# A change to a kernel

A Trainium2 kernel in raw Bass. Each change is traced through the code before it is run; then its result is given, and at the end why.

## The inputs

From the reference program:

~~~python
kernel_name = 'mk_decoder_postln_d1_seqx_r8_24f122'
~~~

The reference program's inputs, by name, type and shape:

~~~text
x: float32 [16, 128, 256]
ctx_512: float32 [16, 128, 64]
L0_attn_Wqkv_w: float32 [288, 256]
L0_attn_Wqkv_b: float32 [288]
L0_attn_out_w: float32 [256, 256]
L0_attn_out_b: float32 [256]
L0_ffn_gate_w: float32 [256, 8]
L0_ffn_base_gate_up: float32 [256, 1024]
L0_ffn_base_down: float32 [512, 256]
L0_ffn_expert_gate_up: float32 [8, 256, 1024]
L0_ffn_expert_down: float32 [8, 512, 256]
~~~

## The kernel

This version passes the check below. Parts that the changes do not touch are left out, as marked.

~~~python
from contextlib import ExitStack
import numpy as np
import concourse.bass as bass
from concourse import mybir
F32 = mybir.dt.float32
F32R = mybir.dt.float32r
BF16 = mybir.dt.bfloat16
ALU = mybir.AluOpType
ACT = mybir.ActivationFunctionType
AX = mybir.AxisListType
B, S, D = 16, 128, 256
HEADS, HD = 16, 16
XKV, XG, XD = 8, 4, 8
INNER, EXPERTS = 512, 8
P = 128
QKV = D + 2 * HD
# ... lines 17 to 22 left out
TILES = GROUP // P
# ... lines 24 to 26 left out
PE_ORDER = [
    ("s_proj", 0, 1), ("c_max", 2, 0), ("s_main", 0, 2), ("s_turn", 0, 3), ("c_max", 3, 0), ("s_res", 0, 1),
    ("c_sum", 1, -1), ("s_main", 1, 2), ("c_shift", 0, 0), ("c_sum", 2, -1), ("s_max", 0, 3), ("c_sum", 3, -1),
    ("c_main", 0, 0), ("c_out", 0, -1), ("s_sum", 0, 2), ("c_main", 1, 0), ("c_out", 1, -1), ("s_max", 1, 3),
    ("c_turn", 0, 1), ("c_main", 2, 0), ("s_out", 0, 2), ("c_max", 0, 1), ("s_qkv", 0, 4), ("s_sum", 1, 2),
# ... lines 32 to 55 stand in the diff
]
DELTAS = [d for order in (PE_ORDER, ACT_ORDER, DVE_ORDER, POOL_ORDER, SP_ORDER) for _, _, d in order]
FIRST_STEP, LAST_STEP = -max(DELTAS), B - 1 - min(DELTAS)
# ... lines 59 to 61 left out
SCORE_USE = {"s_max": ("s_max_read", 2), "s_main": ("s_exp", 2), "c_max": ("c_max_read", 4), "c_main": ("c_exp", 4)}
PROB_USE = {"s_exp": ("s_summed", 2), "c_exp": ("c_summed", 4)}
SUM_USE = {"s_sum": ("s_sum_read", 2), "c_sum": ("c_sum_read", 2)}
MISC_USE = {
# ... lines 66 to 77 stand in the diff
        self.off, self.i, self.stride = off, i, stride
    def at(self, per, plus=0):
        v = per * self.off + plus
# ... lines 81 to 84 left out
    def odd(self):
# ... lines 86 to 89 left out
def wait(eng, sem, seq, per=1, upto=None):
    assert seq.i is None or seq.exists
    if seq.exists:
        eng.wait_ge(sem, seq.at(per, per if upto is None else upto))
class Ring:
# ... lines 95 to 99 left out
    def slot(self, stage, unit, seq, part=0):
        n = self._at(stage, unit, part)
        return ((seq.off - self.uses[n][3]) * len(self.uses) + n) % self.slots
    def wait_free(self, eng, sems, stage, unit, seq, part=0):
        n = self._at(stage, unit, part)
        at = (seq.off - self.uses[n][3]) * len(self.uses) + n
        while True:
# ... lines 107 to 113 left out
            if before.exists:
                eng.wait_ge(sems[name], before.at(per, upto))
                return
def rings():
    score, prob, summed, misc = [], [], [], []
    for stage, unit, delta in ACT_ORDER:
# ... lines 120 to 122 left out
    for stage, unit, delta in PE_ORDER:
# ... lines 124 to 129 left out
        for part, (name, per, upto) in enumerate(MISC_USE.get(stage, [])):
            misc.append((stage, unit, part, delta, name, per, unit + 1 if upto is None else upto))
    return Ring(2, score), Ring(4, prob), Ring(2, summed), Ring(2, misc)
def decoder_layer(nc, x, xT, ctx, ctxT, wqkvT, bqkv, woT, bo, gate_w, base_gu, base_down, exp_gu, exp_down, consts, out):
    with ExitStack() as both:
        def sb(name, shape, dt=F32, scope=both):
            return scope.enter_context(nc.sbuf_tensor(name, shape, dt))
# ... lines 137 to 152 left out
def load_net(eng, net, raw_gu, raw_down, loaded, gu, down):
    g = gu if net is None else gu[bass.ds(net, 1)].squeeze(0) if not isinstance(net, int) else gu[net]
    d = down if net is None else down[bass.ds(net, 1)].squeeze(0) if not isinstance(net, int) else down[net]
    eng.dma_start(raw_gu[:], g.rearrange("(k p) n -> p k n", p=P)).then_inc(loaded, 16)
    eng.dma_start(raw_down[:], d.rearrange("(k p) n -> p k n", p=P)).then_inc(loaded, 16)
def attention(nc, x, xT, ctx, ctxT, wqkvT, bqkv, woT, bo, consts, stream, ident, eps, base_gu, base_down,
# ... lines 159 to 161 left out
    score_ring, prob_ring, sum_ring, misc_ring = rings()
    with ExitStack() as scope:
        def sb(name, shape, dt=F32):
            return scope.enter_context(nc.sbuf_tensor(name, shape, dt))
        def two(name, shape, dt=F32):
            return [sb(f"{name}{p}", shape, dt) for p in range(2)]
        scores = scope.enter_context(nc.psum_tensor("scores", [P, 2, 1024], F32))
        sums = scope.enter_context(nc.psum_tensor("sums", [P, 2, 512], F32))
        misc = scope.enter_context(nc.psum_tensor("misc", [P, 2, 512], F32))
# ... lines 171 to 175 left out
        raw_wqkv, raw_wo = sb("raw_wqkv", [P, 2, QKV]), sb("raw_wo", [P, 2, D])
        wqkv_hi, wqkv_lo = sb("wqkv_hi", [P, 2, QKV], F32R), sb("wqkv_lo", [P, 2, QKV], F32R)
        wo_hi, wo_lo = sb("wo_hi", [P, 2, D], F32R), sb("wo_lo", [P, 2, D], F32R)
        b_qkv, b_o = sb("b_qkv", [P, QKV]), sb("b_o", [P, D])
        xT_in, x_in = two("xT_in", [P, 2, S]), two("x_in", [P, D])
        ctxT_in, ctx_in = two("ctxT_in", [96, 2, S]), two("ctx_in", [P, XKV * XD])
        xT_hi, xT_lo = two("xT_hi", [P, 2, S], F32R), two("xT_lo", [P, 2, S], F32R)
        x_bias = two("x_bias", [P, D])
        qkv = sb("qkv", [P, QKV])
# ... lines 185 to 195 stand in the diff
        rows_c = sb("rows_c", [P, 8, 96], F32R)
# ... lines 197 to 219 stand in the diff
        x_loaded = [scope.enter_context(nc.semaphore(f"x_loaded{p}")) for p in range(2)]
        ctx_loaded = [scope.enter_context(nc.semaphore(f"ctx_loaded{p}")) for p in range(2)]
        wo_loaded = scope.enter_context(nc.semaphore("wo_loaded"))
        def f32(ap):
            return ap.bitcast(F32)
        def run(eng, order, stages):
            def step(s, i=None):
                for stage, unit, delta in order:
                    seq = Seq(s + delta, i, UNROLL)
                    if seq.exists:
                        stages[stage](seq, unit)
            for s in range(FIRST_STEP, LOOP_FROM):
                step(s)
            with eng.Fori(0, LOOP_STEPS // UNROLL) as i:
                for u in range(UNROLL):
                    step(LOOP_FROM + u, i)
            for s in range(LOOP_FROM + LOOP_STEPS, LAST_STEP + 1):
                step(s)
# ... lines 238 to 255 stand in the diff
            sp.dma_start(raw_wqkv[:], wqkvT.rearrange("(k p) n -> p k n", p=P)).then_inc(sem["weights_loaded"], 16)
            sp.dma_start(cst[:], consts[:, 0:CONST_COLS - EXPERTS]).then_inc(sem["consts_loaded"], 16)
            sp.dma_start(b_qkv[:], bqkv.partition_broadcast(P)).then_inc(sem["weights_loaded"], 16)
# ... lines 259 to 261 left out
            def load_xT(seq, unit):
                tokens = bass.ds(seq.at(S), S)
                wait(sp, sem["xT_split"], seq.back(2))
                sp.dma_start(xT_in[seq.odd][:], xT.rearrange("(k p) t -> p k t", p=P)[:, :, tokens])\
                    .then_inc(xT_loaded[seq.odd], 16)
                if seq.i is None and seq.off == 0:
                    load_wo()
            def load_x(seq, unit):
                tokens = bass.ds(seq.at(S), S)
                wait(sp, sem["x_biased"], seq.back(2))
                sp.dma_start(x_in[seq.odd][:], x[tokens, :]).then_inc(x_loaded[seq.odd], 16)
            def load_ctx(seq, unit):
                tokens = bass.ds(seq.at(S), S)
                wait(sp, sem["ctx_k_lo"], seq.back(2))
                wait(sp, sem["ctx_v_set"], seq.back(2))
                sp.dma_start(ctxT_in[seq.odd][:], ctxT[:, :, tokens]).then_inc(ctx_loaded[seq.odd], 16)
                sp.dma_start(ctx_in[seq.odd][:], ctx[tokens, :]).then_inc(ctx_loaded[seq.odd], 16)
# ... lines 279 to 281 left out
                    sp.dma_start(raw_gate[:], gate_w.rearrange("(k p) n -> p k n", p=P)).then_inc(sem["gate_loaded"], 16)
                    sp.dma_start(descending[:], consts[:, CONST_COLS - EXPERTS:]).then_inc(sem["gate_loaded"], 16)
            run(sp, SP_ORDER, dict(load_xT=load_xT, load_x=load_x, load_ctx=load_ctx, load_base=load_base))
# ... lines 285 to 297 stand in the diff
                wait(pool, sem["xT_hi_set"], seq)
                pool.tensor_tensor(xT_lo[p][:], xT_in[p][:], f32(xT_hi[p][:]), ALU.subtract).then_inc(sem["xT_split"], 1)
# ... lines 300 to 309 stand in the diff
                if seq.i is None and seq.off == 0:
# ... lines 311 to 320 stand in the diff
                wait(pool, sem["c_main_full"], seq.back(2), 4)
                for a in range(2):
                    ins = pool.tensor_tensor(
# ... lines 324 to 335 stand in the diff
                k = seq.off % 2
                hi, lo, raw = ((gu_hi0[:, k, :], gu_lo0[:, k, :], raw_gu0[:, k, :]) if seq.off < 2 else
                               (down_hi0[:, 2 * k:2 * k + 2], down_lo0[:, 2 * k:2 * k + 2], raw_down0[:, 2 * k:2 * k + 2]))
                pool.wait_ge(raw_loaded[0], 32)
                pool.tensor_scalar(hi, raw, 1.0, None, ALU.mult).then_inc(sem["net0_hi"], 1)
                pool.wait_ge(sem["net0_hi"], seq.off + 1)
                low = pool.tensor_tensor(lo, raw, f32(hi), ALU.subtract)
                if k:
                    low.then_inc(gu_split if seq.off < 2 else down_split, 1)
                if seq.off == 3:
                    pool.wait_ge(sem["gate_loaded"], 32)
# ... lines 347 to 353 stand in the diff
                p = seq.odd
                wait_loaded(act, ctx_loaded, seq, 2)
                wait(act, sem["ctx_k_set"], seq.back(1))
                act.copy(k_split[:], ctxT_in[p][:]).then_inc(sem["ctx_k_hi"], 1)
            def c_values(seq, unit):
                p = seq.odd
# ... lines 360 to 366 stand in the diff
                wait(act, sem["s_qkv_full"], seq.back(2))
                act.copy(xT_hi[p][:], xT_in[p][:]).then_inc(sem["xT_hi_set"], 1)
                if seq.i is None and seq.off == 0:
                    act.wait_ge(wo_loaded, 32)
                    act.copy(wo_hi[:], raw_wo[:]).then_inc(sem["w_hi"], 1)
            def s_rows(seq, unit):
                p = seq.odd
                wait(act, sem["s_qkv_read"], seq)
                wait(act, sem["s_k_full"], seq.back(1))
                wait(act, sem["s_summed"], seq.back(2), 2)
                q = qkv[:, 0:D].rearrange("p (n c) -> p n c", c=32)
# ... lines 378 to 380 left out
                act.copy(v_s[p][:, :, 0:HD], qkv[:, D + HD:QKV].unsqueeze(1).broadcast_to([P, 2, HD])).then_inc(sem["s_rows_hi"], 1)
            def s_turn(seq, unit):
                wait(act, sem["s_main_full"], seq.back(2), 2)
                for u in range(2):
                    n = misc_ring.slot("s_turn", 0, seq, u)
                    wait(act, sem["s_q_full"], seq, 2, u + 1)
                    act.copy(q_s[seq.odd][0:96, 4 * u:4 * u + 4, :], misc[0:96, n, :].rearrange("p (n t) -> p n t", n=4))\
                        .then_inc(sem["s_q_read"], 1)
            def exp_unit(stage, scores_stage, unit, seq, per, scale, full, exped):
                n, m = score_ring.slot(scores_stage, unit, seq), prob_ring.slot(stage, unit, seq)
                wait(act, sem[full], seq, per, unit + 1)
                prob_ring.wait_free(act, sem, stage, unit, seq)
                act.activation(prob[:, m, :], scores[:, n, :], ACT.Exp, scale=scale).then_inc(sem[exped], 1)
            def s_exp(seq, unit):
# ... lines 395 to 404 stand in the diff
                wait(act, sem["s_out_full"], seq.back(1), 2, unit + 1)
                act.copy(sumT_s[:, unit, :], sums[:, n, :]).then_inc(sem["s_sum_read"], 1)
            def c_read(seq, a):
                n = sum_ring.slot("c_sum", 2 * a, seq)
                wait(act, sem["c_summed"], seq, 4, 2 * a + 2)
                wait(act, sem["c_out_full"], seq.back(1), 2, a + 1)
                act.copy(sumT_c[:, a, :], sums[:, n, :]).then_inc(sem["c_sum_read"], 1)
            def s_proj(seq, unit):
                n = misc_ring.slot("s_proj", 0, seq)
                wait(act, sem["s_ctx_full"], seq)
                wait(act, sem["s_res_full"], seq.back(1))
                act.copy(ctxT_hi[:], misc[:, n, 0:2 * S].rearrange("p (k t) -> p k t", k=2)).then_inc(sem["s_ctx_hi"], 1)
            def log(k, seq):
                wait(act, sem[f"{k}_mv"], seq)
                wait(act, sem[f"{k}_rsqrt0"], seq.back(1))
                act.activation(norm[k]["ln"][:], norm[k]["mv"][:, 1:2], ACT.Ln, bias=eps[:]).then_inc(sem[f"{k}_ln"], 1)
# ... lines 421 to 424 left out
            def s_log(seq, unit):
                log("s", seq)
            def s_rsqrt(seq, unit):
                rsqrt("s", seq)
            def c_log(seq, unit):
                log("c", seq)
            def c_rsqrt(seq, unit):
                rsqrt("c", seq)
            def c_rows(seq, unit):
                wait(act, sem["x1_set"], seq)
                wait(act, sem["c_q_full"], seq.back(1), 2)
# ... lines 436 to 440 left out
                ins.then_inc(sem["c_rows_hi"], 1)
            def c_turn(seq, unit):
                wait(act, sem["c_main_full"], seq.back(2), 4)
                for u in range(2):
                    n = misc_ring.slot("c_turn", 0, seq, u)
                    wait(act, sem["c_q_full"], seq, 2, u + 1)
                    act.copy(q_c[seq.odd][0:96, 4 * u:4 * u + 4, :], misc[0:96, n, :].rearrange("p (n t) -> p n t", n=4))\
                        .then_inc(sem["c_q_read"], 1)
            act.preload_act_table_set("natural_log_exp_and_others")
            act.wait_ge(sem["weights_loaded"], 32)
# ... lines 451 to 459 stand in the diff
            dve.memset(eps[:], EPS).then_inc(sem["tables"], 1)
            dve.wait_ge(sem["consts_loaded"], 16)
            dve.tensor_copy(ident_r[:], cst[:, 0:P]).then_inc(sem["tables"], 1)
            dve.wait_ge(sem["w_hi"], 1)
            dve.tensor_tensor(wqkv_lo[:], raw_wqkv[:], f32(wqkv_hi[:]), ALU.subtract).then_inc(sem["w_split"], 1)
            dve.tensor_copy(ident[:], cst[:, 0:P])
            dve.tensor_copy(ident_b[:], cst[:, 0:P])
            dve.tensor_copy(mask_qk[:], cst[:, P:2 * P].unsqueeze(1).broadcast_to([P, 4, P]))
            dve.tensor_copy(mask_kq[:], cst[:, 2 * P:3 * P].unsqueeze(1).broadcast_to([P, 4, P]))
            for p in range(2):
                dve.tensor_copy(k_s[p][96:128], blk_s[96:128].unsqueeze(2).broadcast_to([32, 2, S]))
                for a in range(2):
                    ins = dve.tensor_copy(k_c[p][96:128, a], blk_c[96:128].unsqueeze(2).broadcast_to([32, 4, S]))
            ins.then_inc(sem["tables"], 1)
            def s_bias(seq, unit):
                n = misc_ring.slot("s_qkv", 0, seq)
                wait(dve, sem["s_qkv_full"], seq)
# ... lines 477 to 491 stand in the diff
                wait(dve, sem["s_main_full"], seq.back(2), 2)
                dve.tensor_tensor(k_s[seq.odd][0:96], misc[0:96, n, 0:S].unsqueeze(1).broadcast_to([96, 2, S]),
                                  blk_s[0:96].unsqueeze(2).broadcast_to([96, 2, S]), ALU.mult).then_inc(sem["s_k_read"], 1)
            def row_max(stage, unit, seq, per, full, read, out_, shifted):
                n = score_ring.slot(stage, unit, seq)
# ... lines 497 to 499 left out
                dve.tensor_reduce(out_[:, 8 * unit:8 * unit + 8], scores[:, n, :].rearrange("p (h k) -> p h k", k=S),
                                  AX.X, ALU.max).then_inc(sem[read], 1)
            def s_max(seq, unit):
                row_max("s_max", unit, seq, 2, "s_max_full", "s_max_read", max_s, "s_shift_full")
            def c_max(seq, unit):
                row_max("c_max", unit, seq, 4, "c_max_full", "c_max_read", max_c, "c_shift_full")
            def shift_rows(stage, seq, q, neg, full, read):
                n = misc_ring.slot(stage, 0, seq)
                wait(dve, sem[full], seq)
                dve.tensor_tensor(q[seq.odd][96:128], misc[0:32, n, 0:S].unsqueeze(1).broadcast_to([32, 8, S]),
                                  neg.unsqueeze(2).broadcast_to([32, 8, S]), ALU.mult).then_inc(sem[read], 1)
            def s_shift(seq, unit):
                shift_rows("s_shift", seq, q_s, neg_s, "s_shift_full", "s_shift_read")
            def c_shift(seq, unit):
                shift_rows("c_shift", seq, q_c, neg_c, "c_shift_full", "c_shift_read")
            def s_den(seq, b):
                n = misc_ring.slot("s_out", b, seq)
# ... lines 517 to 533 stand in the diff
                dve.tensor_tensor(ctxT_lo[:], misc[:, n, 0:2 * S].rearrange("p (k t) -> p k t", k=2), f32(ctxT_hi[:]),
                                  ALU.subtract).then_inc(sem["s_ctx_read"], 1)
            def s_res(seq, unit):
                n = misc_ring.slot("s_res", 0, seq)
                wait(dve, sem["s_res_full"], seq)
                wait(dve, sem["x_biased"], seq)
                wait(dve, sem["x1_set"], seq.back(2))
                dve.tensor_tensor(pre1[seq.odd][:], misc[:, n, 0:D], x_bias[seq.odd][:], ALU.add).then_inc(sem["s_res_read"], 1)
            def s_stats(seq, unit):
                wait(dve, sem["s_res_read"], seq)
                stats("s", seq, pre1[seq.odd])
            def c_stats(seq, unit):
                wait(dve, sem["c_res"], seq)
# ... lines 547 to 552 left out
            def c_aggr(seq, unit):
# ... lines 554 to 561 left out
            def newton(k, seq, unit):
                r, t, mv, done = norm[k]["r"], norm[k]["t"], norm[k]["mv"], sem[f"{k}_newton"]
                if unit == 0:
                    wait(dve, sem[f"{k}_rsqrt0"], seq)
                    wait(dve, sem["x1_set" if k == "s" else "x2_set"], seq.back(1))
                    dve.tensor_scalar(t[:, 0:1], mv[:, 1:2], EPS, r[:], ALU.add, ALU.mult).then_inc(done, 1)
                elif unit == 1:
                    wait(dve, done, seq, 3, 1)
                    dve.tensor_scalar(t[:, 1:2], t[:, 0:1], r[:], -0.5, ALU.mult, ALU.mult).then_inc(done, 1)
                else:
                    wait(dve, done, seq, 3, 2)
                    dve.scalar_tensor_tensor(t[:, 2:3], t[:, 1:2], 1.5, r[:], ALU.add, ALU.mult).then_inc(done, 1)
# ... lines 574 to 577 left out
            def s_ln(seq, unit):
                wait(dve, sem["s_newton"], seq, 3)
                if seq.i is not None or seq.off >= UNROLL:
                    wait(dve, sem["c_res"], seq.back(UNROLL))
                dve.tensor_scalar(x1[seq.off % UNROLL][:], pre1[seq.odd][:], norm["s"]["mv"][:, 0:1], norm["s"]["t"][:, 2:3],
                                  ALU.subtract, ALU.mult).then_inc(sem["x1_set"], 1)
            def c_keys(seq, unit):
                p = seq.odd
                wait(dve, sem["ctx_k_hi"], seq)
                dve.tensor_tensor(k_split[64:96], ctxT_in[p][64:96], f32(k_split[64:96]), ALU.subtract).then_inc(sem["ctx_k_lo"], 1)
            def c_rows(seq, unit):
                wait(dve, sem["c_rows_hi"], seq)
                for a in range(2):
                    ins = dve.tensor_tensor(
                        rows_c[:, 4 * a:4 * a + 4, 32:64].rearrange("p g (j d) -> p g j d", j=4),
                        x1[seq.off % UNROLL][:, P * a:P * a + P].rearrange("p (j g d) -> p g j d", j=4, g=4),
                        f32(rows_c[:, 4 * a:4 * a + 4, 0:32]).rearrange("p g (j d) -> p g j d", j=4), ALU.subtract)
                ins.then_inc(sem["c_rows_lo"], 1)
            def c_den(seq, a):
                n = misc_ring.slot("c_out", a, seq)
# ... lines 598 to 610 stand in the diff
                wait(dve, sem["c_ctx"], seq, 2)
                wait(dve, sem["x1_set"], seq)
                wait(dve, sem["x2_set"], seq.back(2))
                dve.tensor_tensor(pre2[seq.odd][:], ctx_c[:], x1[seq.off % UNROLL][:], ALU.add).then_inc(sem["c_res"], 1)
            def c_ln(seq, unit):
                wait(dve, sem["c_newton"], seq, 3)
                dve.tensor_scalar(stream[:, bass.ds(seq.at(1), 1), :].squeeze(1), pre2[seq.odd][:], norm["c"]["mv"][:, 0:1],
# ... lines 618 to 624 stand in the diff
        @block.tensor
        def _(pe):
            def three(out_, a_hi, a_lo, w_hi, w_lo, first, last):
# ... lines 628 to 630 left out
            def s_qkv(seq, unit):
                p, n = seq.odd, misc_ring.slot("s_qkv", 0, seq)
                wait(pe, sem["xT_split"], seq)
                misc_ring.wait_free(pe, sem, "s_qkv", 0, seq)
                for k in range(2):
                    mm = three(misc[:, n, 0:QKV], xT_hi[p][:, k, :], xT_lo[p][:, k, :], wqkv_hi[:, k, :], wqkv_lo[:, k, :],
                               k == 0, k == 1)
                mm.then_inc(sem["s_qkv_full"], 1)
            def s_turn(seq, unit):
                wait(pe, sem["s_rows_lo"], seq)
                if seq.i is None and seq.off == 0:
                    pe.wait_ge(sem["tables"], 3)
                for u in range(2):
                    n = misc_ring.slot("s_turn", 0, seq, u)
                    misc_ring.wait_free(pe, sem, "s_turn", 0, seq, u)
                    for j in range(4):
                        mm = pe.transpose(misc[0:96, n, S * j:S * j + S].bitcast(F32R), rows_s[:, 4 * u + j, :], ident_r[:])
                    mm.then_inc(sem["s_q_full"], 1)
                n = misc_ring.slot("s_turn", 0, seq, 2)
                misc_ring.wait_free(pe, sem, "s_turn", 0, seq, 2)
                pe.transpose(misc[0:96, n, 0:S].bitcast(F32R), rows_s[:, 8, :], ident_r[:]).then_inc(sem["s_k_full"], 1)
            def s_max(seq, unit):
# ... lines 653 to 655 left out
                score_ring.wait_free(pe, sem, "s_max", unit, seq)
                for bank in range(2):
                    at = 512 * bank
                    pe.matmul(scores[:, n, at:at + 512], ident_b[:], mask_qk[:], start=True, stop=False)
                    for v in range(2):
                        mm = pe.matmul(scores[:, n, at + 256 * v:at + 256 * v + 256], q_s[p][0:96, 4 * unit + 2 * bank + v, :],
                                       k_s[p][0:96], start=False, stop=(v == 1))
                mm.then_inc(sem["s_max_full"], 1)
            def shift(stage, seq, maxima, read, per, full):
                n = misc_ring.slot(stage, 0, seq)
                wait(pe, sem[read], seq, per)
                misc_ring.wait_free(pe, sem, stage, 0, seq)
                pe.transpose(misc[0:32, n, 0:S], maxima[:], ident[:]).then_inc(sem[full], 1)
            def s_shift(seq, unit):
                shift("s_shift", seq, max_s, "s_max_read", 2, "s_shift_full")
            def c_shift(seq, unit):
                shift("c_shift", seq, max_c, "c_max_read", 4, "c_shift_full")
            def s_main(seq, b):
                p, n = seq.odd, score_ring.slot("s_main", b, seq)
                wait(pe, sem["s_shift_read"], seq)
                score_ring.wait_free(pe, sem, "s_main", b, seq)
                for bank in range(2):
                    at = 512 * bank
                    pe.matmul(scores[:, n, at:at + 512], ident_b[:], mask_kq[:], start=True, stop=False)
                    mm = pe.matmul(scores[:, n, at:at + 512], k_s[p][:, b, :], q_s[p][:, 4 * bank:4 * bank + 4, :],
                                   start=False, stop=True)
# ... lines 682 to 694 stand in the diff
                wait(pe, sem[read], seq, 2, unit + 1)
                misc_ring.wait_free(pe, sem, stage, unit, seq)
                for j in range(4):
                    mm = pe.transpose(misc[:, n, S * j:S * j + S], source[:, unit, S * j:S * j + S], ident[:])
                mm.then_inc(sem[full], 1)
            def s_out(seq, b):
                turn_sums("s_out", seq, b, sumT_s, "s_sum_read", "s_out_full")
            def c_out(seq, a):
                turn_sums("c_out", seq, a, sumT_c, "c_sum_read", "c_out_full")
            def s_proj(seq, unit):
                n = misc_ring.slot("s_proj", 0, seq)
                wait(pe, sem["s_ctx"], seq, 2)
                misc_ring.wait_free(pe, sem, "s_proj", 0, seq)
                for k in range(2):
                    mm = pe.transpose(misc[:, n, S * k:S * k + S], ctx_s[seq.odd][:, P * k:P * k + P], ident[:])
                mm.then_inc(sem["s_ctx_full"], 1)
            def s_res(seq, unit):
                n = misc_ring.slot("s_res", 0, seq)
                wait(pe, sem["s_ctx_read"], seq)
                if seq.i is None and seq.off == 0:
                    pe.wait_ge(sem["wo_split"], 1)
                misc_ring.wait_free(pe, sem, "s_res", 0, seq)
                for k in range(2):
                    mm = three(misc[:, n, 0:D], ctxT_hi[:, k, :], ctxT_lo[:, k, :], wo_hi[:, k, :], wo_lo[:, k, :],
                               k == 0, k == 1)
                mm.then_inc(sem["s_res_full"], 1)
            def c_turn(seq, unit):
                wait(pe, sem["c_rows_lo"], seq)
                for u in range(2):
                    n = misc_ring.slot("c_turn", 0, seq, u)
                    misc_ring.wait_free(pe, sem, "c_turn", 0, seq, u)
                    for j in range(4):
                        mm = pe.transpose(misc[0:96, n, S * j:S * j + S].bitcast(F32R), rows_c[:, 4 * u + j, :], ident_r[:])
                    mm.then_inc(sem["c_q_full"], 1)
            def c_max(seq, unit):
                p, n = seq.odd, score_ring.slot("c_max", unit, seq)
                wait(pe, sem["c_q_read"], seq, 2, unit // 2 + 1)
                wait(pe, sem["ctx_k_set"], seq)
                score_ring.wait_free(pe, sem, "c_max", unit, seq)
                for v in range(2):
                    mm = pe.matmul(scores[:, n, 512 * v:512 * v + 512], q_c[p][0:96, 2 * unit + v, :],
                                   k_c[p][0:96, unit // 2], start=True, stop=True)
                mm.then_inc(sem["c_max_full"], 1)
            def c_main(seq, unit):
                p, n, a = seq.odd, score_ring.slot("c_main", unit, seq), unit // 2
                wait(pe, sem["c_shift_read"], seq)
                score_ring.wait_free(pe, sem, "c_main", unit, seq)
                for v in range(2):
                    mm = pe.matmul(scores[:, n, 512 * v:512 * v + 512], k_c[p][:, a, 2 * (unit % 2) + v, :],
                                   q_c[p][:, 4 * a:4 * a + 4, :], start=True, stop=True)
                mm.then_inc(sem["c_main_full"], 1)
# ... lines 746 to 760 stand in the diff
                         s_proj=s_proj, s_res=s_res, c_turn=c_turn, c_max=c_max, c_shift=c_shift, c_main=c_main,
                         c_sum=c_sum, c_out=c_out))
def experts(nc, exp_gu, exp_down, stream, ident, eps, router, weights0, out):
    raw_gate, gate_hi, gate_lo, descending = router
    raw_gu0, raw_down0, gu_hi0, gu_lo0, down_hi0, down_lo0, raw_loaded, gu_split, down_split = weights0
    with ExitStack() as scope:
        def sb(name, shape, dt=F32):
            return scope.enter_context(nc.sbuf_tensor(name, shape, dt))
        inner = scope.enter_context(nc.psum_tensor("inner", [P, 4, 512], F32))
# ... lines 770 to 791 left out
        sem = {n: scope.enter_context(nc.semaphore("b_" + n)) for n in names}
        def f32(ap):
            return ap.bitcast(F32)
        def run(eng, net):
            net(Seq(0))
            with eng.Fori(0, EXPERTS // 2 - 1) as i:
                net(Seq(1, i))
                net(Seq(2, i))
            net(Seq(EXPERTS - 1))
            net(Seq(EXPERTS))
        def upto(eng, s, seq, per, plus):
            if seq.i is not None or per * seq.off + plus > 0:
                eng.wait_ge(s, seq.at(per, plus))
# ... lines 805 to 825 left out
        def _(pool):
            def split_next(seq, k):
# ... lines 828 to 834 left out
                pool.tensor_tensor(hi, raw, zeros[:, 0:1024] if k < 2 else zeros[:, 0:1024].rearrange("p (a b) -> p a b", b=D),
                                   ALU.add).then_inc(sem["w_hi"], 1)
# ... lines 837 to 840 left out
            def net(seq, last=False):
                for g in range(GROUPS):
                    for c in range(4):
                        upto(pool, sem["hidden_hi_set"], seq, 16, 4 * g + c + 1)
                        upto(pool, sem["y_full"], seq, 8, 2 * g - 2)
                        pool.tensor_tensor(hidden_lo[g % 2][:, c], hidden[g % 2][:, c], f32(hidden_hi[g % 2][:, c]),
                                           ALU.subtract).then_inc(sem["hidden_lo_set"], 1)
# ... lines 848 to 856 left out
        def _(act):
            def stream_high(g):
                act.wait_ge(sem["sT_full"], g + 1)
                act.copy(sT_hi[:, :, GROUP * g:GROUP * g + GROUP], y[:, g % 2]).then_inc(sem["sT_hi_set"], 1)
# ... lines 861 to 876 left out
            def high(seq, g, c):
                upto(act, sem["hidden_set"], seq, 16, 4 * g + c + 1)
                upto(act, sem["y_full"], seq, 8, 2 * g - 2)
                act.copy(hidden_hi[g % 2][:, c], hidden[g % 2][:, c]).then_inc(sem["hidden_hi_set"], 1)
# ... lines 881 to 997 left out
        def _(pe):
            def turn_stream(g):
# ... lines 1000 to 1002 left out
                for k in range(2):
                    for t in range(TILES):
                        mm = pe.transpose(y[:, g % 2, k, P * t:P * t + P], stream[:, TILES * g + t, P * k:P * k + P], ident[:])
                mm.then_inc(sem["sT_full"], 1)
            def router_logits(g):
# ... lines 1008 to 1010 left out
                for k in range(2):
                    pe.matmul(o, gate_hi[:, k, :], sT_hi[:, k, cols], start=(k == 0), stop=False)
                    pe.matmul(o, gate_lo[:, k, :], sT_hi[:, k, cols], start=False, stop=False)
                    mm = pe.matmul(o, gate_hi[:, k, :], sT_lo[:, k, cols], start=False, stop=(k == 1))
                mm.then_inc(sem["logits_full"], 1)
            def turn_logits():
                pe.wait_ge(sem["logits_read"], GROUPS)
                pe.wait_ge(sem["y_read"], 4)
                for t in range(B):
                    mm = pe.transpose(y[:, 1, 0, EXPERTS * t:EXPERTS * t + EXPERTS], logitsT[:, P * t:P * t + P],
# ... lines 1021 to 1024 left out
            def inner_products(seq, g):
# ... lines 1026 to 1029 left out
                for c in range(4):
                    upto(pe, sem["hidden_set"], seq, 16, 4 * g + c - 1)
                    for half in range(2):
                        bank = 2 * (c % 2) + half
                        at = slice(INNER * half + P * c, INNER * half + P * c + P)
                        for k in range(2):
                            pe.matmul(inner[:, bank, :], gu_hi[p][:, k, at], sT_hi[:, k, cols], start=(k == 0), stop=False)
                            pe.matmul(inner[:, bank, :], gu_hi[p][:, k, at], sT_lo[:, k, cols], start=False, stop=False)
                            mm = pe.matmul(inner[:, bank, :], gu_lo[p][:, k, at], sT_hi[:, k, cols], start=False, stop=(k == 1))
# ... lines 1039 to 1041 left out
            def outer_products(seq, g):
# ... lines 1043 to 1046 left out
                for bank in range(2):
# ... lines 1048 to 1050 left out
                    for v in range(2):
                        t = 2 * bank + v
                        for c in range(4):
# ... lines 1054 to 1058 left out
                            mm = pe.matmul(o, h_lo, down_hi[p][:, c, :], start=False, stop=(c == 3))
# ... lines 1060 to 1110 left out
~~~

## The check

Each version is built for the chip and then run in the instruction-level simulator with its race detector on. The run must end, and the outputs must be finite and agree with the reference within bounds. A version can fail by a data race, a semaphore race, a deadlock, NaN or inf, wrong values, a read of memory that it has not written, or a refusal by the build. The simulator fills memory that was never written with NaN and refuses most reads of bytes that still belong to an earlier tile.

## Change 1, to the kernel above

~~~diff
--- before.py
+++ after.py
@@ -32,24 +32,23 @@
     ("s_shift", 0, 3), ("c_main", 3, 0), ("s_out", 1, 2), ("c_max", 1, 1), ("c_sum", 0, 0),
 ]
 ACT_ORDER = [
-    ("s_proj", 0, 1), ("c_high", 2, -1), ("c_keys", 0, 1), ("s_turn", 0, 3), ("s_exp", 0, 2), ("c_log", 0, -2),
-    ("s_high", 0, 2), ("s_split", 0, 4), ("c_read", 0, -1), ("c_rsqrt", 0, -2), ("s_exp", 1, 2), ("s_log", 0, 1),
-    ("s_rsqrt", 0, 1), ("s_high", 1, 2), ("c_read", 1, -1), ("c_rows", 0, 1), ("c_exp", 0, 0), ("s_read", 0, 2),
-    ("c_exp", 1, 0), ("c_turn", 0, 1), ("c_high", 0, 0), ("c_exp", 2, 0), ("c_values", 0, 1), ("s_read", 1, 2),
-    ("c_high", 1, 0), ("c_exp", 3, 0), ("s_rows", 0, 4),
+    ("s_proj", 0, 1), ("c_keys", 0, 1), ("s_turn", 0, 3), ("s_exp", 0, 2), ("c_log", 0, -2),
+    ("s_split", 0, 4), ("c_read", 0, -1), ("c_rsqrt", 0, -2), ("s_exp", 1, 2), ("s_log", 0, 1),
+    ("s_rsqrt", 0, 1), ("c_read", 1, -1), ("c_rows", 0, 1), ("c_exp", 0, 0), ("s_read", 0, 2),
+    ("c_exp", 1, 0), ("c_turn", 0, 1), ("c_exp", 2, 0), ("c_values", 0, 1), ("s_read", 1, 2),
+    ("c_exp", 3, 0), ("s_rows", 0, 4),
 ]
 DVE_ORDER = [
-    ("s_den", 1, 1), ("s_out", 0, 1), ("s_out", 1, 1), ("c_max", 1, 0), ("s_rows", 0, 3), ("s_proj", 0, 1),
-    ("c_max", 2, 0), ("c_aggr", 0, -2), ("c_keys", 0, 1), ("c_high", 3, -1), ("s_turn", 0, 3), ("c_max", 3, 0),
+    ("s_den", 1, 1), ("s_out", 1, 1), ("c_max", 1, 0), ("s_rows", 0, 3), ("s_proj", 0, 1),
+    ("c_max", 2, 0), ("c_aggr", 0, -2), ("c_keys", 0, 1), ("s_turn", 0, 3), ("c_max", 3, 0),
     ("s_res", 0, 1), ("s_stats", 0, 1), ("s_aggr", 0, 1), ("c_newton", 0, -2), ("c_shift", 0, 0), ("s_newton", 0, 1),
     ("s_newton", 1, 1), ("c_newton", 1, -2), ("s_newton", 2, 1), ("c_newton", 2, -2), ("s_ln", 0, 1), ("s_max", 0, 3),
     ("c_ln", 0, -2), ("c_rows", 0, 1), ("c_den", 0, -1), ("c_den", 1, -1), ("c_out", 0, -1), ("c_out", 1, -1),
-    ("s_max", 1, 3), ("c_res", 0, -1), ("s_den", 0, 2), ("c_stats", 0, -1), ("c_max", 0, 1), ("s_bias", 0, 4),
+    ("s_max", 1, 3), ("c_res", 0, -1), ("s_den", 0, 2), ("c_stats", 0, -1), ("s_out", 0, 2), ("c_max", 0, 1), ("s_bias", 0, 4),
     ("s_shift", 0, 3),
 ]
 POOL_ORDER = [
-    ("s_low", 0, 2), ("s_split", 0, 4), ("c_keys", 0, 1), ("s_low", 1, 2), ("c_low", 0, 0), ("x_bias", 0, 2),
-    ("c_low", 1, 0), ("c_values", 0, 1), ("c_low", 2, 0), ("c_low", 3, 0), ("net0", 0, 4),
+    ("s_split", 0, 4), ("c_keys", 0, 1), ("x_bias", 0, 2), ("net0", 0, 4),
 ]
 SP_ORDER = [
     ("load_xT", 0, 4), ("load_ctx", 0, 2), ("load_base", 0, 2), ("load_x", 0, 2),
@@ -66,12 +65,12 @@
     "s_qkv": [("s_qkv_read", 1, 1)],
     "s_turn": [("s_q_read", 2, 1), ("s_q_read", 2, 2), ("s_k_read", 1, 1)],
     "s_shift": [("s_shift_read", 1, 1)],
-    "s_out": [("s_out_read", 2, None)],
+    "s_out": [("s_ctx", 2, None)],
     "s_proj": [("s_ctx_read", 1, 1)],
     "s_res": [("s_res_read", 1, 1)],
     "c_turn": [("c_q_read", 2, 1), ("c_q_read", 2, 2)],
     "c_shift": [("c_shift_read", 1, 1)],
-    "c_out": [("c_out_read", 2, None)],
+    "c_out": [("c_ctx", 2, None)],
 }
 class Seq:
     def __init__(self, off, i=None, stride=2):
@@ -185,11 +184,10 @@
         rows_s = sb("rows_s", [P, 9, 96], F32R)
         q_s = two("q_s", [P, 8, S], F32R)
         k_s = two("k_s", [P, 2, S], F32R)
-        v_s = two("v_s", [P, 2, 192], F32R)
+        v_s = two("v_s", [P, 2, 192])
         max_s = sb("max_s", [P, 32])
         sumT_s = sb("sumT_s", [P, 2, 512])
         rden_s = sb("rden_s", [P, 2, 8])
-        raw_s = sb("raw_s", [P, 2, 8, HD])
         ctx_s = two("ctx_s", [P, D])
         ctxT_hi, ctxT_lo = sb("ctxT_hi", [P, 2, S], F32R), sb("ctxT_lo", [P, 2, S], F32R)
         pre1, x1 = two("pre1_", [P, D]), [sb(f"x1_{p}", [P, D]) for p in range(UNROLL)]
@@ -197,23 +195,22 @@
         q_c = two("q_c", [P, 8, S], F32R)
         k_split = sb("k_split", [96, 2, S], F32R)
         k_c = two("k_c", [P, 2, 4, S], F32R)
-        v_c = two("v_c", [P, 2, 640], F32R)
+        v_c = two("v_c", [P, 2, 640])
         max_c = sb("max_c", [P, 32])
         sumT_c = sb("sumT_c", [P, 2, 512])
         rden_c = sb("rden_c", [P, 2, 16])
-        raw_c = sb("raw_c", [P, 2, 4, 4, XD])
         ctx_c = sb("ctx_c", [P, D])
         pre2 = two("pre2_", [P, D])
-        prob, prob_hi, prob_lo = sb("prob", [P, 4, 1024]), sb("prob_hi", [P, 4, 1024], F32R), sb("prob_lo", [P, 4, 1024], F32R)
+        prob = sb("prob", [P, 4, 1024])
         norm = {k: dict(stats=sb(f"stats_{k}", [P, 6]), mv=sb(f"mv_{k}", [P, 2]), ln=sb(f"ln_{k}", [P, 1]),
                         r=sb(f"r_{k}", [P, 1]), t=sb(f"t_{k}", [P, 3])) for k in "sc"}
         names = """consts_loaded gate_loaded weights_loaded w_hi w_split wo_split tables values_set
             xT_hi_set xT_split x_biased s_qkv_full s_qkv_read s_rows_hi s_rows_lo s_q_full s_q_read s_k_full s_k_read
-            s_max_full s_max_read s_shift_full s_shift_read s_main_full s_exp s_prob_hi s_prob_lo s_summed s_sum_read
-            s_out_full s_out_read s_ctx s_ctx_full s_ctx_hi s_ctx_read s_res_full s_res_read s_stats s_mv s_ln s_rsqrt0
+            s_max_full s_max_read s_shift_full s_shift_read s_main_full s_exp s_summed s_sum_read
+            s_out_full s_den_set s_ctx s_ctx_full s_ctx_hi s_ctx_read s_res_full s_res_read s_stats s_mv s_ln s_rsqrt0
             s_newton x1_set
-            ctx_k_hi ctx_k_lo ctx_k_set ctx_v_hi ctx_v_set c_rows_hi c_rows_lo c_q_full c_q_read c_max_full c_max_read c_shift_full
-            c_shift_read c_main_full c_exp c_prob_hi c_prob_hi3 c_prob_lo c_summed c_sum_read c_out_full c_out_read c_ctx c_res
+            ctx_k_hi ctx_k_lo ctx_k_set ctx_v_set c_rows_hi c_rows_lo c_q_full c_q_read c_max_full c_max_read c_shift_full
+            c_shift_read c_main_full c_exp c_summed c_sum_read c_out_full c_den_set c_ctx c_res
             c_stats c_mv c_ln c_rsqrt0 c_newton x2_set net0_hi""".split()
         sem = {n: scope.enter_context(nc.semaphore(n)) for n in names}
         xT_loaded = [scope.enter_context(nc.semaphore(f"xT_loaded{p}")) for p in range(2)]
@@ -238,18 +235,6 @@
         def wait_loaded(eng, sems, seq, loads=1):
             v = 16 * loads * (seq.off // 2 + 1)
             eng.wait_ge(sems[seq.odd], v if seq.i is None else seq.i * (8 * loads * seq.stride) + v)
-        def high_part(eng, k, seq, unit):
-            m = prob_ring.slot(f"{k}_exp", unit, seq)
-            wait(eng, sem[f"{k}_exp"], seq, {"s": 2, "c": 4}[k], unit + 1)
-            if (k, unit) == ("c", 3):
-                eng.tensor_copy(prob_hi[:, m, :], prob[:, m, :]).then_inc(sem["c_prob_hi3"], 1)
-            else:
-                eng.copy(prob_hi[:, m, :], prob[:, m, :]).then_inc(sem[f"{k}_prob_hi"], 1)
-        def wait_high(eng, k, seq, unit):
-            if (k, unit) == ("c", 3):
-                wait(eng, sem["c_prob_hi3"], seq)
-            else:
-                wait(eng, sem[f"{k}_prob_hi"], seq, {"s": 2, "c": 3}[k], unit + 1)
         block = scope.enter_context(nc.Block())
         @block.sync
         def _(sp):
@@ -285,13 +270,13 @@
         @block.gpsimd
         def _(pool):
             for p in range(2):
-                pool.memset(f32(v_s[p][:]), 0.0)
-                zero = pool.memset(f32(v_c[p][:]), 0.0)
+                pool.memset(v_s[p][:], 0.0)
+                zero = pool.memset(v_c[p][:], 0.0)
             zero.then_inc(sem["values_set"], 1)
             pool.wait_ge(sem["values_set"], 1)
             for p in range(2):
-                pool.memset(f32(v_s[p][:, :, HD:HD + 1]), 1.0)
-                one = pool.memset(f32(v_c[p][:].rearrange("p a (j s) -> p a j s", j=4)[:, :, :, XD:XD + 1]), 1.0)
+                pool.memset(v_s[p][:, :, HD:HD + 1], 1.0)
+                one = pool.memset(v_c[p][:].rearrange("p a (j s) -> p a j s", j=4)[:, :, :, XD:XD + 1], 1.0)
             one.then_inc(sem["values_set"], 1)
             def s_split(seq, unit):
                 p = seq.odd
@@ -300,10 +285,6 @@
                 if seq.i is None and seq.off == 0:
                     pool.wait_ge(sem["w_hi"], 2)
                     pool.tensor_tensor(wo_lo[:], raw_wo[:], f32(wo_hi[:]), ALU.subtract).then_inc(sem["wo_split"], 1)
-            def s_low(seq, unit):
-                n = prob_ring.slot("s_exp", unit, seq)
-                wait_high(pool, "s", seq, unit)
-                pool.tensor_tensor(prob_lo[:, n, :], prob[:, n, :], f32(prob_hi[:, n, :]), ALU.subtract).then_inc(sem["s_prob_lo"], 1)
             def bias(seq, unit):
                 p = seq.odd
                 wait_loaded(pool, x_loaded, seq)
@@ -311,10 +292,6 @@
                     pool.wait_ge(wo_loaded, 32)
                 wait(pool, sem["s_res_read"], seq.back(2))
                 pool.tensor_tensor(x_bias[p][:], x_in[p][:], b_o[:], ALU.add).then_inc(sem["x_biased"], 1)
-            def c_low(seq, unit):
-                n = prob_ring.slot("c_exp", unit, seq)
-                wait_high(pool, "c", seq, unit)
-                pool.tensor_tensor(prob_lo[:, n, :], prob[:, n, :], f32(prob_hi[:, n, :]), ALU.subtract).then_inc(sem["c_prob_lo"], 1)
             def c_keys(seq, unit):
                 p = seq.odd
                 wait(pool, sem["ctx_k_lo"], seq)
@@ -324,12 +301,6 @@
                         k_c[p][0:96, a], f32(k_split[:, a, :]).unsqueeze(1).broadcast_to([96, 4, S]),
                         blk_c[0:96].unsqueeze(2).broadcast_to([96, 4, S]), ALU.mult)
                 ins.then_inc(sem["ctx_k_set"], 1)
-            def c_values(seq, unit):
-                p = seq.odd
-                place = v_c[p][:].rearrange("p a (j s) -> p a j s", j=4)
-                wait(pool, sem["ctx_v_hi"], seq)
-                pool.tensor_tensor(place[:, :, :, XD + 1:2 * XD + 1], ctx_in[p][:].rearrange("p (a j d) -> p a j d", a=2, j=4),
-                                   f32(place[:, :, :, 0:XD]), ALU.subtract).then_inc(sem["ctx_v_set"], 1)
             def net0(seq, unit):
                 if seq.i is not None or seq.off >= 4:
                     return
@@ -347,7 +318,7 @@
                     pool.tensor_scalar(gate_hi[:], raw_gate[:], 1.0, None, ALU.mult).then_inc(sem["net0_hi"], 1)
                     pool.wait_ge(sem["net0_hi"], 5)
                     pool.tensor_tensor(gate_lo[:], raw_gate[:], f32(gate_hi[:]), ALU.subtract)
-            run(pool, POOL_ORDER, dict(s_split=s_split, net0=net0, x_bias=bias, s_low=s_low, c_low=c_low, c_keys=c_keys, c_values=c_values))
+            run(pool, POOL_ORDER, dict(s_split=s_split, net0=net0, x_bias=bias, c_keys=c_keys))
         @block.scalar
         def _(act):
             def c_keys(seq, unit):
@@ -360,7 +331,7 @@
                 wait_loaded(act, ctx_loaded, seq, 2)
                 wait(act, sem["c_summed"], seq.back(2), 4)
                 act.copy(v_c[p][:].rearrange("p a (j s) -> p a j s", j=4)[:, :, :, 0:XD],
-                         ctx_in[p][:].rearrange("p (a j d) -> p a j d", a=2, j=4)).then_inc(sem["ctx_v_hi"], 1)
+                         ctx_in[p][:].rearrange("p (a j d) -> p a j d", a=2, j=4)).then_inc(sem["ctx_v_set"], 1)
             def s_split(seq, unit):
                 p = seq.odd
                 wait_loaded(act, xT_loaded, seq)
@@ -395,10 +366,6 @@
                 exp_unit("s_exp", "s_main", unit, seq, 2, SCALE_S, "s_main_full", "s_exp")
             def c_exp(seq, unit):
                 exp_unit("c_exp", "c_main", unit, seq, 4, SCALE_X, "c_main_full", "c_exp")
-            def s_high(seq, unit):
-                high_part(act, "s", seq, unit)
-            def c_high(seq, unit):
-                high_part(act, "c", seq, unit)
             def s_read(seq, unit):
                 n = sum_ring.slot("s_sum", unit, seq)
                 wait(act, sem["s_summed"], seq, 2, unit + 1)
@@ -451,9 +418,9 @@
             act.copy(wqkv_hi[:], raw_wqkv[:]).then_inc(sem["w_hi"], 1)
             act.wait_ge(sem["tables"], 1)
             act.wait_ge(sem["values_set"], 2)
-            run(act, ACT_ORDER, dict(s_split=s_split, s_rows=s_rows, s_turn=s_turn, s_exp=s_exp, s_high=s_high, s_read=s_read,
+            run(act, ACT_ORDER, dict(s_split=s_split, s_rows=s_rows, s_turn=s_turn, s_exp=s_exp, s_read=s_read,
                                      s_proj=s_proj, s_log=s_log, s_rsqrt=s_rsqrt, c_keys=c_keys, c_values=c_values, c_rows=c_rows,
-                                     c_turn=c_turn, c_exp=c_exp, c_high=c_high, c_read=c_read, c_log=c_log, c_rsqrt=c_rsqrt))
+                                     c_turn=c_turn, c_exp=c_exp, c_read=c_read, c_log=c_log, c_rsqrt=c_rsqrt))
         @block.vector
         def _(dve):
             dve.memset(max_s[:], 0.0)
@@ -477,15 +444,13 @@
                 wait(dve, sem["s_rows_lo"], seq.back(1))
                 dve.tensor_tensor(qkv[:], misc[:, n, 0:QKV], b_qkv[:], ALU.add).then_inc(sem["s_qkv_read"], 1)
             def s_rows(seq, unit):
-                p = seq.odd
                 wait(dve, sem["s_rows_hi"], seq)
                 dve.tensor_tensor(rows_s[:, 0:8, 32:64], qkv[:, 0:D].rearrange("p (n c) -> p n c", c=32),
                                   f32(rows_s[:, 0:8, 0:32]), ALU.subtract)
                 dve.tensor_tensor(rows_s[:, 8, 64:96].rearrange("p (r d) -> p r d", d=HD),
                                   qkv[:, D:D + HD].unsqueeze(1).broadcast_to([P, 2, HD]),
-                                  f32(rows_s[:, 8, 0:32]).rearrange("p (r d) -> p r d", d=HD), ALU.subtract)
-                dve.tensor_tensor(v_s[p][:, :, HD + 1:2 * HD + 1], qkv[:, D + HD:QKV].unsqueeze(1).broadcast_to([P, 2, HD]),
-                                  f32(v_s[p][:, :, 0:HD]), ALU.subtract).then_inc(sem["s_rows_lo"], 1)
+                                  f32(rows_s[:, 8, 0:32]).rearrange("p (r d) -> p r d", d=HD), ALU.subtract)\
+                    .then_inc(sem["s_rows_lo"], 1)
             def s_turn(seq, unit):
                 n = misc_ring.slot("s_turn", 0, seq, 2)
                 wait(dve, sem["s_k_full"], seq)
@@ -517,17 +482,16 @@
                 part = misc[:, n, :].rearrange("p (i h s) -> p i h s", i=4, h=2)
                 wait(dve, sem["s_out_full"], seq, 2, b + 1)
                 wait(dve, sem["s_ctx"], seq.back(1), 2, b + 1)
-                dve.reciprocal(rden_s[:, b, :].rearrange("p (h i) -> p i h", h=2), part[:, :, :, HD:HD + 1].squeeze(3))
-                both_parts = part[:, :, :, 0:2 * (HD + 1)].rearrange("p i h (two d) -> p i h d two", two=2)[:, :, :, 0:HD, :]
-                dve.tensor_reduce(raw_s[:, b].rearrange("p (h i) d -> p i h d", h=2), both_parts, AX.X, ALU.add)\
-                    .then_inc(sem["s_out_read"], 1)
+                dve.reciprocal(rden_s[:, b, :].rearrange("p (h i) -> p i h", h=2), part[:, :, :, HD:HD + 1].squeeze(3))\
+                    .then_inc(sem["s_den_set"], 1)
             def s_out(seq, b):
-                wait(dve, sem["s_out_read"], seq, 2, b + 1)
+                n = misc_ring.slot("s_out", b, seq)
+                part = misc[:, n, :].rearrange("p (i h s) -> p h i s", i=4, h=2)
+                wait(dve, sem["s_den_set"], seq, 2, b + 1)
                 wait(dve, sem["s_ctx_full"], seq.back(2))
-                dve.tensor_tensor(ctx_s[seq.odd][:].rearrange("p (n b d) -> p n b d", b=2, d=HD)[:, :, b, :], raw_s[:, b],
-                                  rden_s[:, b, :].unsqueeze(2).broadcast_to([P, 8, HD]), ALU.mult).then_inc(sem["s_ctx"], 1)
-            def c_high(seq, unit):
-                high_part(dve, "c", seq, unit)
+                dve.tensor_tensor(ctx_s[seq.odd][:].rearrange("p (h i b d) -> p h i b d", h=2, b=2, d=HD)[:, :, :, b, :],
+                                  part[:, :, :, 0:HD], rden_s[:, b, :].rearrange("p (h i) -> p h i", h=2).unsqueeze(3)
+                                  .broadcast_to([P, 2, 4, HD]), ALU.mult).then_inc(sem["s_ctx"], 1)
             def s_proj(seq, unit):
                 n = misc_ring.slot("s_proj", 0, seq)
                 wait(dve, sem["s_ctx_hi"], seq)
@@ -598,13 +562,14 @@
                 part = misc[:, n, :].rearrange("p (g j s) -> p g j s", g=4, j=4)
                 wait(dve, sem["c_out_full"], seq, 2, a + 1)
                 wait(dve, sem["c_ctx"], seq.back(1), 2, a + 1)
-                dve.reciprocal(rden_c[:, a, :].rearrange("p (g j) -> p g j", g=4), part[:, :, :, XD:XD + 1].squeeze(3))
-                both_parts = part[:, :, :, 0:2 * (XD + 1)].rearrange("p g j (two d) -> p g j d two", two=2)[:, :, :, 0:XD, :]
-                dve.tensor_reduce(raw_c[:, a], both_parts, AX.X, ALU.add).then_inc(sem["c_out_read"], 1)
+                dve.reciprocal(rden_c[:, a, :].rearrange("p (g j) -> p g j", g=4), part[:, :, :, XD:XD + 1].squeeze(3))\
+                    .then_inc(sem["c_den_set"], 1)
             def c_out(seq, a):
-                wait(dve, sem["c_out_read"], seq, 2, a + 1)
+                n = misc_ring.slot("c_out", a, seq)
+                part = misc[:, n, :].rearrange("p (g j s) -> p g j s", g=4, j=4)
+                wait(dve, sem["c_den_set"], seq, 2, a + 1)
                 wait(dve, sem["c_res"], seq.back(1))
-                dve.tensor_tensor(ctx_c[:, P * a:P * a + P].rearrange("p (j g d) -> p g j d", j=4, g=4), raw_c[:, a],
+                dve.tensor_tensor(ctx_c[:, P * a:P * a + P].rearrange("p (j g d) -> p g j d", j=4, g=4), part[:, :, :, 0:XD],
                                   rden_c[:, a, :].rearrange("p (g j) -> p g j", g=4).unsqueeze(3).broadcast_to([P, 4, 4, XD]),
                                   ALU.mult).then_inc(sem["c_ctx"], 1)
             def c_res(seq, unit):
@@ -618,7 +583,7 @@
                                   norm["c"]["t"][:, 2:3], ALU.subtract, ALU.mult).then_inc(sem["x2_set"], 1)
             dve.wait_ge(sem["values_set"], 2)
             dve.wait_ge(sem["weights_loaded"], 32)
-            run(dve, DVE_ORDER, dict(c_high=c_high, s_bias=s_bias, s_rows=s_rows, s_turn=s_turn, s_max=s_max, s_shift=s_shift, s_out=s_out,
+            run(dve, DVE_ORDER, dict(s_bias=s_bias, s_rows=s_rows, s_turn=s_turn, s_max=s_max, s_shift=s_shift, s_out=s_out,
                                      s_proj=s_proj, s_res=s_res, s_ln=s_ln, c_keys=c_keys, c_rows=c_rows, c_max=c_max,
                                      c_shift=c_shift, c_out=c_out, c_res=c_res, c_ln=c_ln, s_den=s_den, c_den=c_den, s_stats=s_stats,
                                      c_stats=c_stats, s_aggr=s_aggr, c_aggr=c_aggr, s_newton=s_newton, c_newton=c_newton))
@@ -682,13 +647,12 @@
                 mm.then_inc(sem["s_main_full"], 1)
             def s_sum(seq, b):
                 p, n, m = seq.odd, sum_ring.slot("s_sum", b, seq), prob_ring.slot("s_exp", b, seq)
-                wait(pe, sem["s_prob_lo"], seq, 2, b + 1)
+                wait(pe, sem["s_exp"], seq, 2, b + 1)
+                wait(pe, sem["s_rows_hi"], seq)
                 sum_ring.wait_free(pe, sem, "s_sum", b, seq)
                 v = v_s[p][:].rearrange("p h s -> p (h s)")
                 for h in range(2):
-                    w = v[:, P * h:P * h + P]
-                    pe.matmul(sums[:, n, :], w, prob_hi[:, m, 512 * h:512 * h + 512], start=(h == 0), stop=False)
-                    mm = pe.matmul(sums[:, n, :], w, prob_lo[:, m, 512 * h:512 * h + 512], start=False, stop=(h == 1))
+                    mm = pe.matmul(sums[:, n, :], v[:, P * h:P * h + P], prob[:, m, 512 * h:512 * h + 512], start=(h == 0), stop=(h == 1))
                 mm.then_inc(sem["s_summed"], 1)
             def turn_sums(stage, seq, unit, source, read, full):
                 n = misc_ring.slot(stage, unit, seq)
@@ -746,15 +710,14 @@
             def c_sum(seq, unit):
                 p, a, m = seq.odd, unit // 2, prob_ring.slot("c_exp", unit, seq)
                 n = sum_ring.slot("c_sum", 2 * a, seq)
-                wait(pe, sem["c_prob_lo"], seq, 4, unit + 1)
+                wait(pe, sem["c_exp"], seq, 4, unit + 1)
                 wait(pe, sem["ctx_v_set"], seq)
                 if unit % 2 == 0:
                     sum_ring.wait_free(pe, sem, "c_sum", unit, seq)
                 for v in range(2):
                     j = 2 * (unit % 2) + v
-                    w = v_c[p][:, a, P * j:P * j + P]
-                    pe.matmul(sums[:, n, :], w, prob_hi[:, m, 512 * v:512 * v + 512], start=(j == 0), stop=False)
-                    mm = pe.matmul(sums[:, n, :], w, prob_lo[:, m, 512 * v:512 * v + 512], start=False, stop=(j == 3))
+                    mm = pe.matmul(sums[:, n, :], v_c[p][:, a, P * j:P * j + P], prob[:, m, 512 * v:512 * v + 512],
+                                   start=(j == 0), stop=(j == 3))
                 mm.then_inc(sem["c_summed"], 1)
             pe.wait_ge(sem["w_split"], 1)
             run(pe, PE_ORDER, dict(s_qkv=s_qkv, s_turn=s_turn, s_max=s_max, s_shift=s_shift, s_main=s_main, s_sum=s_sum, s_out=s_out,
~~~

### Trace

1. Hunks in the diff's order.
- `ACT_ORDER` and `POOL_ORDER` lose the high/low stages, and Pool also loses `c_values`. `DVE_ORDER` loses `c_high`, and `("s_out", 0, 1)` becomes `("s_out", 0, 2)` after `c_stats`.
- `MISC_USE` frees the `s_out` and `c_out` slots on `s_ctx` and `c_ctx`.
- `v_s` and `v_c` become F32. `raw_s`, `raw_c`, `prob_hi` and `prob_lo` go.
- `s_den_set` and `c_den_set` are new names. The prob-half, `ctx_v_hi`, `s_out_read` and `c_out_read` names go.
- The helpers `high_part` and `wait_high` go, and the memsets drop `f32`.
- Pool loses `s_low`, `c_low` and `c_values`. ACT `c_values` increments `ctx_v_set`.
- DVE `s_rows` stops writing `v_s` and increments from its second subtraction.
- `s_den` and `c_den` keep only the reciprocal. `s_out` and `c_out` multiply straight from `misc`.
- PE `s_sum` and `c_sum` multiply F32 `prob`, waiting on `s_exp` plus `s_rows_hi`, or on `c_exp`.

2. Are the new matmul operands legal, and do the windows still fit? `v` is 384 columns, and window `P*h:P*h+P` takes 0:128 and 128:256. Head 1 starts at column 192, which is offset 64 in its window, matching `s`=64 in the `(i h s)` view. For `v_c`, 160 columns per j minus a window step of 128 gives offset 32j, matching `s`=32. Both operands are F32, the moving count is 512, and the output is one 512-column bank, within the limit the Trainium skill gives on its TensorE page (128×512 for every dtype). Columns 17..32 of `v_s`, formerly the low part, hold zeros from `pool.memset(v_s[p][:], 0.0)`; nothing reads the resulting rows.

3. Accumulation flags: `s_sum` has start at h=0 and stop at h=1. `c_sum` has j=0,1 from unit 0 and j=2,3 from unit 1, with start only at j=0 and stop at j=3. There is one group per bank.

4. Who orders PE's reads of `v_s`? ACT `s_rows` ends with `act.copy(v_s[p][:, :, 0:HD], ...).then_inc(sem["s_rows_hi"], 1)`, and PE now has `wait(pe, sem["s_rows_hi"], seq)`. The ones and zeros come from Pool, and ACT ran `act.wait_ge(sem["values_set"], 2)` before its loop, so they are ordered through ACT. Overwriting `v_s` two tiles later needs `s_summed` back(2) at 2 per tile. For tile 2 that is value 2, both sums of tile 0.

5. `v_c`: the only writer in the loop is ACT `c_values`, after `c_summed` back(2), and PE waits `ctx_v_set`. Could SP overwrite `ctx_in` early? `load_ctx` waits `ctx_v_set` back(2), now raised by the one reader of `ctx_in`. `ctxT_in` is covered by `ctx_k_lo`, which follows `ctx_k_hi`. Nothing lost with Pool's block guarded anything else.

6. `qkv` and `rows_s`: `s_bias` overwrites `qkv` after `s_rows_lo` back(1). DVE raises that after waiting `s_rows_hi`, so ACT's copies of `qkv`, the v copy included, are finished. Both DVE subtractions run on one queue, and the increment sits on the later one. ACT's next write of `rows_s` waits `s_k_full` back(1), behind PE's wait on `s_rows_lo`.

7. `prob` ring, six uses per step in four slots: `s_exp` 0 and 1, then `c_exp` 0..3. `s_exp` 0 follows `c_exp` 0 of the previous step's tile, `s_exp` 1 follows `c_exp` 1, `c_exp` 0 and 1 follow the previous tile's 2 and 3, and `c_exp` 2 and 3 follow `s_exp` 0 and 1. The frees are `c_summed` and `s_summed`, raised by the only remaining reader, PE. PE issues `c_sum` 1,2,3 at -1 before `c_main` 0, `s_sum` 0 before `c_main` 2, and `s_sum` 1 before `c_main` 3, so no cycle forms.

8. Does the later freeing of `misc` deadlock? Uses per PE step: s_proj 0, s_turn 1,2,3, s_res 4, c_shift 5, c_out 6,7, c_turn 8,9, s_out0 10, s_qkv 11, s_shift 12, s_out1 13. Fourteen is even, so slots are index mod 2.
- `c_turn` (8,9) follows `c_out` (6,7) and needs `c_ctx` 1 and 2. DVE runs `c_rows`, both `c_den`, both `c_out`. They need PE's `c_out` pair, issued before `c_turn`, and `c_res` back(1) from the previous step. No loop.
- `s_shift` (12) follows `s_out` 0 and needs `s_ctx` unit 0 of tile s+2. DVE now has `s_den` 0, `c_stats`, `s_out` 0, then `c_max` 0, `s_bias`, `s_shift`. Left at its old place in the next step, that `s_out` would sit behind DVE's `s_shift`, which needs PE's; the move to delta 2 removes this cycle.
- The next step's `s_turn` u0 (15) follows `s_out` 1 (13). DVE starts that step with `s_den` 1, `s_out` 1, needing only PE's index 13. PE `s_proj` ahead of it already waits both `s_ctx` counts.

9. Are the new counts monotone? In step s DVE does unit 1 of tile s+1, then unit 0 of tile s+2. So `s_ctx` and `s_den_set` rise as tile 0 unit 0 (step -2) to 1, tile 0 unit 1 (step -1) to 2, tile 1 unit 0 (step -1) to 3. That agrees with `2*t+unit+1` at the first, loop and last tiles; at the tail, tile 15 unit 1 comes in step 14, reaching 32. One engine increments each. The minimum and maximum deltas stay -2 and 4.

10. Data hazards of `s_den`/`s_out`: `rden_s` is written, `s_den_set` raised, and `s_out` waits on it, so the same-engine read is covered (the Vector page of the Trainium skill says queue order alone does not cover it). The next `s_den` waits `s_ctx` back(1) before overwriting. PE touches that bank again only after `s_ctx`. `ctx_s` waits `s_ctx_full` back(2), and `ctx_c` waits `c_res` back(1).

11. Shapes: the `s_out` output `(h i b d)` is 2·4·2·16=256, sliced to [P,2,4,16]. `part` `p h i s` sliced to 16 matches it, and `rden_s` broadcasts to [P,2,4,16] in (h i) order, the order the reciprocal wrote. `c_out` has [P,4,4,8] for all three. Each instruction has one PSUM tensor input, permitted by the Trainium skill's PSUM page, and three free dims. Values are hi·prob/den in full F32, so precision does not fall.

12. Leftover names: no printed line still uses a removed semaphore or buffer. `p` in DVE `s_rows` is no longer needed. Some wait lines and parts of `rings` are left out. SBUF use shrinks by more than 32 KiB per partition.

13. No fault was found. The riskiest new access is DVE `s_out` reading `misc` after `s_den`, with PE due to refill that bank; `"s_out": [("s_ctx", 2, None)]` closes it, and the moved `("s_out", 0, 2)` keeps it free of a cycle. The forecast is a pass, with residual risk in the unseen lines.

Verdict before the run: it passes the check (chance of passing: 90 in 100).

### Result

The version passed the check. It also gave the right result on a Trainium2 chip.

## Why change 1 passed

A near version deadlocked:

~~~text
DeadlockException: Deadlock detected!
simulate(): machine quiescent with 28 timeline(s) still parked — deadlock:
  core 0 I-1507: parked on SemWait { wait: SyncWait { sync_type: semaphore, id: 125, ant_name: Some("s_shift_full"), wait_mode: sem_ge_imm, wait_value: Some(2), wait_reg: None }, receive_overhead_ns: 7 }
  core 0 I-263: parked on SemWait { wait: SyncWait { sync_type: semaphore, id: 112, ant_name: Some("xT_hi_set"), wait_mode: sem_ge_imm, wait_value: Some(4), wait_reg: None }, receive_overhead_ns: 35 }
[cut]
~~~

From that version to this one:

~~~diff
--- before.py
+++ after.py
@@ -40,10 +40,10 @@
 ]
 DVE_ORDER = [
-    ("s_den", 1, 1), ("s_out", 0, 1), ("s_out", 1, 1), ("c_max", 1, 0), ("s_rows", 0, 3), ("s_proj", 0, 1),
+    ("s_den", 1, 1), ("s_out", 1, 1), ("c_max", 1, 0), ("s_rows", 0, 3), ("s_proj", 0, 1),
     ("c_max", 2, 0), ("c_aggr", 0, -2), ("c_keys", 0, 1), ("s_turn", 0, 3), ("c_max", 3, 0),
     ("s_res", 0, 1), ("s_stats", 0, 1), ("s_aggr", 0, 1), ("c_newton", 0, -2), ("c_shift", 0, 0), ("s_newton", 0, 1),
     ("s_newton", 1, 1), ("c_newton", 1, -2), ("s_newton", 2, 1), ("c_newton", 2, -2), ("s_ln", 0, 1), ("s_max", 0, 3),
     ("c_ln", 0, -2), ("c_rows", 0, 1), ("c_den", 0, -1), ("c_den", 1, -1), ("c_out", 0, -1), ("c_out", 1, -1),
-    ("s_max", 1, 3), ("c_res", 0, -1), ("s_den", 0, 2), ("c_stats", 0, -1), ("c_max", 0, 1), ("s_bias", 0, 4),
+    ("s_max", 1, 3), ("c_res", 0, -1), ("s_den", 0, 2), ("c_stats", 0, -1), ("s_out", 0, 2), ("c_max", 0, 1), ("s_bias", 0, 4),
     ("s_shift", 0, 3),
 ]
~~~

The weak place is the two-slot `misc` ring. An `s_out` slot is now freed by `s_ctx`, which DVE raises only after its multiply, not after the earlier reduction. Counted over `PE_ORDER`, a step makes fourteen uses of `misc`. `s_shift` is use 12, two after `s_out` unit 0 at use 10, so PE's `s_shift` waits for that unit's `s_ctx`. DVE's own `s_shift` waits for `s_shift_full`. The multiply must therefore stand before DVE's `s_shift` in the same step, and `("s_out", 0, 2)` after `c_stats` puts it there.

The near version kept `("s_out", 0, 1)` in the next step, behind `("s_shift", 0, 3)`. Tile 0's `s_shift` comes in step -3, where `s_out` at delta 2 has no tile. Tile 1's comes in step -2, after tile 0's `s_out`. DVE then waits for `s_shift_full` at 2, PE waits for `s_ctx`, and `s_ctx` lies behind DVE's wait. The message names exactly `s_shift_full` with `wait_value: Some(2)`. It prints no wait on `s_ctx`, so PE's side comes from the code. The wait on `xT_hi_set` is likely downstream.

The deciding rule comes from the code: a ring slot's freeing increment must not stand behind, on its queue, a wait that needs the slot's next use. This version also gave the right result on a chip.

The trace in hindsight. Step 8 decided it, naming the cycle and the move that removes it.

Step 2, "nothing reads the resulting rows", is false: `act.copy(sumT_s[:, unit, :], sums[:, n, :])` copies them and PE turns them; only `s_den` and `s_out` leave them out, reading columns 0 to 16 of each 64-column group.

Step 8, "needing only PE's index 13", is false: `s_out` also waits `s_ctx_full` at `seq.back(2)`, raised by an `s_proj` two PE steps earlier, so no cycle follows.

Step 11, "hi·prob/den", misnames an operand: `v_s` and `v_c` are now F32, so ACT's copies from `qkv` and `ctx_in` hold the whole value, not a high part.

The other counts hold on recount, among them fourteen uses, 32 at the tail and over 32 KiB saved. Steps 7, 8 and 10 lean on the partly left-out `wait_free`, and step 12 names left-out lines; the pass settles those doubts for this version.

To carry over. When a change makes a later instruction free a ring slot, find the slot's next use and check that the freeing increment does not stand, on its own queue, behind a wait that needs that use.
